# A change to a kernel

A Trainium2 kernel in raw Bass. Each change is traced through the code before it is run; then its result is given, and at the end why.

## The inputs

From the reference program:

~~~python
kernel_name = 'mk_vit_tower_d1_tok_img1024_r4_f1b3a9'
~~~

The reference program's inputs, by name, type and shape:

~~~text
x: float32 [32, 3, 96, 96]
L0_tok_W: float32 [256, 768]
L0_tok_b: float32 [256]
L0_tok_class_token: float32 [1, 1, 256]
L0_tok_pos_embedding: float32 [1, 37, 256]
L0_attn_ln1_w: float32 [256]
L0_attn_ln1_b: float32 [256]
L0_attn_q_w: float32 [256, 256]
L0_attn_q_b: float32 [256]
L0_attn_k_w: float32 [256, 256]
L0_attn_k_b: float32 [256]
L0_attn_v_w: float32 [256, 256]
L0_attn_v_b: float32 [256]
L0_attn_o_w: float32 [256, 256]
L0_attn_o_b: float32 [256]
L0_attn_ln2_w: float32 [256]
L0_attn_ln2_b: float32 [256]
L0_attn_fc_w: float32 [1024, 256]
L0_attn_fc_b: float32 [1024]
L0_attn_proj_w: float32 [256, 1024]
L0_attn_proj_b: float32 [256]
L0_ffn_gate_w: float32 [16, 256]
L0_ffn_Wg: float32 [16, 1024, 256]
L0_ffn_Wu: float32 [16, 1024, 256]
L0_ffn_Wd: float32 [16, 256, 1024]
L0_ffn_Sg: float32 [512, 256]
L0_ffn_Su: float32 [512, 256]
L0_ffn_Sd: float32 [256, 512]
~~~

## The kernel

This version passes the check below. Parts that the changes do not touch are left out, as marked.

~~~python
from contextlib import ExitStack
import numpy as np
import concourse.bass as bass
from concourse import mybir
P = 128
IMAGES, GRID, PATCH_K = 32, 36, 768
SEQ = GRID + 1
T = IMAGES * SEQ
TILES = -(-T // P)
TP = TILES * P
D = 256
KC = D // P
TKC = PATCH_K // P
H, HD = 16, 16
HH = H // 2
GROUPS = 4
HG = H // GROUPS
LAST = 32
MLP = 1024
MC = MLP // P
E = 16
C = int(T * 2.0 / E)
HC = C // 2
HR = -(-HC // 16) * 16
SH = 512
SC = SH // P
ROW = D + E
BASE = SEQ + 2
BITS = 30
WAYS = 8
RBITS = 3
ROUNDS = BITS // RBITS
NOWHERE = 4096.0
# ... lines 34 to 40 stand in the diff
SPLIT = 256.0
XSPLIT = 64.0
PSPLIT = 16.0
SPLIT_TILES = range(2, 4)
HALVES = 8
HSPLIT = 4.0
DSCALE = HSPLIT * SPLIT
PIECES = (0, 2, 4, 6, 1, 3, 5, 7)
# ... lines 49 to 55 stand in the diff
COLS = 16
B_QKV, B_O, B_PROJ, BIASES = 0, 3 * D, 4 * D, 5 * D
PARTS = (0, 32, 64)
BP = PARTS[-1] + 1
K_ID, K_TRI = 0, P
K_CHUNK = 2 * P
K_PART = K_CHUNK + TILES * E
K_LIM = K_PART + TILES * E
K_IOTA = K_LIM + TILES * E
K_SAME = K_IOTA + HC
K_STEP = K_SAME + P
KCOLS = K_STEP + ROUNDS
F32 = mybir.dt.float32
BF16 = mybir.dt.bfloat16
F16 = mybir.dt.float16
I32 = mybir.dt.int32
U32 = mybir.dt.uint32
ALU = mybir.AluOpType
ACT = mybir.ActivationFunctionType
AX = mybir.AxisListType.X
class Step:
    def __init__(self, i, c, finds=None):
        self.i, self.c, self.par = i, c, c % 2
        self.finds = isinstance(i, int) and i * 2 + c < FOUND_LATE if finds is None else finds
    @property
    def n(self):
        return self.i * 2 + self.c
    @property
    def half(self):
        return self.i + self.c // 2
    def off(self, k):
        return Step(self.i, self.c + k, None if isinstance(self.i, int) else self.finds)
    def times(self, per, plus):
        return self.i * (2 * per) + (self.c * per + plus)
def vit_tower(nc, patches, sel, wtok, base, wqkv, bias, wo, wfc, wproj, cols, gate,
              wsh, wsd, wex, consts, out):
    with ExitStack() as ctx:
# ... lines 93 to 96 left out
        bank = [ctx.enter_context(nc.psum_tensor(f"bank{n}", [P, 512], F32)) for n in range(8)]
# ... lines 98 to 108 left out
        ps_gate, ps_up, ps_down = (bank[2], bank[5]), (bank[3], bank[6]), (bank[4], bank[7])
# ... lines 110 to 126 left out
        wproj_s = sb("wproj_s", [P, MC, D])
# ... lines 128 to 130 left out
        wex_s = [sb(f"wex_s{b}", [P, WEX]) for b in range(2)]
        patch_s = [sb(f"patch_s{b}", [P, TKC, P]) for b in range(2)]
        h_all = sb("h_all", [P, TILES, D])
        x_all = sb("x_all", [P, TILES, D])
# ... lines 135 to 145 left out
        x2_16 = [sb(f"x2_16{b}", [P, KC, P], F16) for b in range(2)]
        col2 = sb("col2", [P, 2 * KC])
        attnT = sb("attnT", [P, KC, P])
        hidT = sb("hidT", [P, MC, P])
# ... lines 150 to 152 left out
        vx = [sb(f"vx{b}", [P, H, HD]) for b in range(2)]
        hsh_s = sb("hsh_s", [P, TP])
        scratch = sb("scratch", [P, SCRATCH])
        prod = [scratch[:, g * HH * D:(g + 1) * HH * D] for g in range(2)]
        late = sb("late", [P, HH * D])
        qkt = sb("qkt", [P, H, H])
        den = sb("den", [P, H])
        rden = sb("rden", [P, H])
# ... lines 161 to 188 left out
        flat3 = lambda t: t[:].rearrange("p k n -> p (k n)")
        hshT = [flat3(wtok_s)[:, 0:TP], flat3(wqkv_s)[:, 0:TP], wex_s[1][:, WGU:WGU + TP], hsh_s[:]]
        as16 = lambda t: flat3(t).bitcast(F16)
        n16 = WGU // HALVES
        nsh = KC * 2 * SH
        wsh_raw = wex_s[1][:, 0:nsh]
        wsh16 = [as16(wsh_s)[:, b * nsh:(b + 1) * nsh] for b in range(2)]
        y16 = flat3(x_all).bitcast(F16).rearrange("p (s b k c) -> p s b k c", b=2, k=KC, c=2 * P)
        nfc = KC * MLP
        ntok, npatch = TKC * D, TKC * P
        raw_patch = {t: wex_s[0][:, nfc + i * npatch:nfc + (i + 1) * npatch].rearrange("p (k n) -> p k n", k=TKC)
                     for i, t in enumerate(SPLIT_TILES)}
        taken1 = KC * 2 * SH
        def place1(n):
# ... lines 203 to 205 left out
            return wex_s[1][:, taken1 - n:taken1]
        wtok16 = [place1(ntok // 2).bitcast(F16).rearrange("p (k n) -> p k n", k=TKC) for _ in range(2)]
        patch16 = {}
        for i, t in enumerate(SPLIT_TILES):
            lo = nfc + (len(SPLIT_TILES) + i) * npatch
            patch16[t] = [wex_s[0][:, lo + b * npatch // 2:lo + (b + 1) * npatch // 2].bitcast(F16)
# ... lines 212 to 214 left out
        base_rest = [place1(D)[0:3 * BASE] for _ in range(2)]
        base_part = [place1(D // 2)[0:3 * BASE].bitcast(BF16) for _ in range(2)]
        wo9 = place1(GROUPS * D).rearrange("p (r n) -> p r n", r=GROUPS)
        wfc_raw = wex_s[0][:, 0:nfc]
        wfc16 = [as16(wfc_s)[:, b * nfc:(b + 1) * nfc] for b in range(2)]
        def w16(par, part, piece):
            at = PIECES.index(piece)
            if par == 0:
                return as16((wfc_s, wproj_s)[part])[:, at * n16:(at + 1) * n16]
            if part == 0:
                return as16(wsh_s)[:, at * n16:(at + 1) * n16]
            return as16((wtok_s, wqkv_s)[at // 4])[:, at % 4 * n16:(at % 4 + 1) * n16]
        def two_of(par, part, n):
            if par == 0:
                return as16((wfc_s, wproj_s)[part])[:, 2 * n * n16:2 * (n + 1) * n16]
            if part == 0:
                return as16(wsh_s)[:, 2 * n * n16:2 * (n + 1) * n16]
            return as16((wtok_s, wqkv_s)[n // 2])[:, n % 2 * 2 * n16:(n % 2 + 1) * 2 * n16]
        def pair_place(q):
            return 8 if q == 1 else 16 + 8 * (q % 2)
        slot_g = [sb(f"slot_g{b}", [HR, 2], U32) for b in range(2)]
        slot_s = [sb(f"slot_s{b}", [HR, 2], U32) for b in range(2)]
        assert T + 2 * (HR - HC) <= TP
        weight = [sb(f"weight{b}", [HC, 2]) for b in range(2)]
        xg = [sb(f"xg{b}", [HR, 2, ROW]) for b in range(2)]
        taken = 0
        def part(n):
            nonlocal taken
            taken += n
            assert taken <= SCRATCH
            return scratch[:, taken - n:taken]
# ... lines 246 to 253 stand in the diff
        w_in = {n: sem(f"in_{n}") for n in ("bias", "consts", "tok", "qkv", "o", "o9", "proj", "moe")}
        fc_in = [sem(f"fc_in{b}") for b in range(KC)]
        patch_in = [sem(f"patch_in{b}") for b in range(2)]
        first_in = [sem(f"first_in{c}") for c in range(4)]
        late_in = [sem(f"late_in{b}") for b in range(2)]
        raw_in = {t: sem(f"raw_in{t}") for t in SPLIT_TILES}
        base_made, marks_in = sem("base_made"), [sem(f"marks_in{b}") for b in range(2)]
        tokhi_made, toklo_made, phi_made, plo_made = sem("tokhi_made"), sem("toklo_made"), sem("phi_made"), sem("plo_made")
        rest_in, var_made, root_made = sem("rest_in"), sem("var_made"), sem("root_made")
        gu_in = [[sem(f"gu_in{b}{h}") for h in range(2)] for b in range(2)]
        dn_in = [sem(f"dn_in{b}") for b in range(2)]
        y_out = [sem(f"y_out{b}") for b in range(2)]
        score_out = sem("score_out")
        init_out = sem("init_out")
        spare_made, eo_cleared = sem("spare_made"), sem("eo_cleared")
        ones_made, casts_made, bias_made = sem("ones_made"), sem("casts_made"), sem("bias_made")
        bias_out, bias_in = sem("bias_out"), sem("bias_in")
        tok_done, h_copied = sem("tok_done"), sem("h_copied")
        a_stats, a_shift, a_rstd, x0_made, xh_made = sem("a_stats"), sem("a_shift"), sem("a_rstd"), sem("x0_made"), sem("xh_made")
        xh_turned, xnT_made = sem("xh_turned"), sem("xnT_made")
        qk_done, v_done, neg_made, exp_made, v_made = sem("qk_done"), sem("v_done"), sem("neg_made"), sem("exp_made"), sem("v_made")
        qk_made = sem("qk_made")
        prod_made, num_done, own_made = sem("prod_made"), sem("num_done"), sem("own_made")
        attnT_made, o_done = sem("attnT_made"), sem("o_done")
        x1_made, c_stats, c_rstd, x2_made = sem("x1_made"), sem("c_stats"), sem("c_rstd"), sem("x2_made")
        x2_turned, x2T_made = sem("x2_turned"), sem("x2T_made")
        x2hi_made, x2lo_made = sem("x2hi_made"), sem("x2lo_made")
        fchi_made, fclo_made, col2_made = sem("fchi_made"), sem("fclo_made"), sem("col2_made")
        fc_done, hid_made = sem("fc_done"), sem("hid_made")
        proj_done, hx_made, h2_made = sem("proj_done"), sem("hx_made"), sem("h2_made")
        f_stats, f_rstd, y_made = sem("f_stats"), sem("f_rstd"), sem("y_made")
        y_turned, yT_made = sem("y_turned"), sem("yT_made")
        v_passed, a_passed, p_passed = sem("v_passed"), sem("a_passed"), sem("p_passed")
        v_chain, p_chain = sem("v_chain"), sem("p_chain")
        mean_made = sem("mean_made")
        logits_done, centred, exps_made, scores_made = sem("logits_done"), sem("centred"), sem("exps_made"), sem("scores_made")
        ways_made, score_turned, scoreT_made = sem("ways_made"), sem("score_turned"), sem("scoreT_made")
        cmp_made, counted = sem("cmp_made"), sem("counted")
        cut_turned = sem("cut_turned")
        split_made, prefixed = sem("split_made"), sem("prefixed")
        digits_made, hot_made, slots_done, slots_made = sem("digits_made"), sem("hot_made"), sem("slots_done"), sem("slots_made")
        sgu_done, sgel_made, shid_made = sem("sgu_done"), sem("sgel_made"), sem("shid_made")
        sd_done, init_made = sem("sd_done"), sem("init_made")
        sup_made, phid_made, gef_made, part_made = sem("sup_made"), sem("phid_made"), sem("gef_made"), sem("part_made")
        hot0_made, slot0_done, slot0_made = sem("hot0_made"), sem("slot0_done"), sem("slot0_made")
        wsh_halved, y_halved = sem("wsh_halved"), sem("y_halved")
        slot_copied = sem("slot_copied")
        row_in = [sem(f"row_in{b}") for b in range(2)]
        whi_made, wlo_made = sem("whi_made"), sem("wlo_made")
        xhi_made, xlo_made = sem("xhi_made"), sem("xlo_made")
        x_turned, xgT_made = sem("x_turned"), sem("xgT_made")
        egu_done, egel_made, ehid_made = sem("egu_done"), sem("egel_made"), sem("ehid_made")
        down_done, eoT_made, e_turned, eo_made = sem("down_done"), sem("eoT_made"), sem("e_turned"), sem("eo_made")
        scattered, weight_made, place_made = sem("scattered"), sem("weight_made"), sem("place_made")
        dhi_made, dlo_made, hhi_made, hlo_made = sem("dhi_made"), sem("dlo_made"), sem("hhi_made"), sem("hlo_made")
# ... lines 309 to 314 stand in the diff
        width = lambda lo: min(SPAN, T - lo)
        rows_of = lambda t: min(P, T - t * P)
        SHARED = [(lo, m) for lo in range(0, TP, SPAN) for m in range(SC)]
        EARLY = 4
        REUSE = lambda j: 2 if j < EARLY + 2 else 4
        RAW = 2
        BLOCK = 12
        STEPS = BLOCK * (len(SHARED) - EARLY)
        LATER = len(SHARED) - EARLY
        CHAIN_ROUNDS = 72
        compare_of = lambda r: CHAIN_ROUNDS + (5 * r - 1 if r else 0)
        BESIDE = (0, 0, 1, 2, 3, 4, 4, 5, 5, 6, 7, 7, 8, 8, 9, 9)
        @block.sync
        def _(sp):
            def load_patch(s):
                sp.dma_start(patch_s[s.par][:], patches[s.n]).then_inc(late_in[s.par], 16)
            third = lambda c: slice(c * CHUNK, (c + 1) * CHUNK)
            half = TKC // 2
            marks = sel.bitcast(BF16)
            sp.dma_start(wtok_s[:, third(0), :], wtok[:, third(0), :]).then_inc(first_in[0], 16)
            sp.dma_start(patch_s[0][:, third(1), :], patches[0, :, third(1), :]).then_inc(first_in[1], 16)
            sp.dma_start(wtok_s[:, third(2), :], wtok[:, third(2), :]).then_inc(first_in[2], 16)
            sp.dma_start(base_s[:], base).then_inc(w_in["tok"], 16)
            sp.dma_start(sel16[:, 0:2 * P], marks[:, 0:2 * P]).then_inc(marks_in[0], 16)
            sp.dma_start(patch_s[1][:, 0:half, :], patches[1, :, 0:half, :]).then_inc(patch_in[1], 16)
            sp.dma_start(raw_patch[2], patches[2]).then_inc(raw_in[2], 16)
            sp.wait_ge(bias_made, 5)
            sp.dma_start(parts.rearrange("n (p j) -> p n j", p=P), bpart[:]).then_inc(bias_out, 16)
# ... lines 343 to 350 left out
            def load_half_gu(s, e, h):
                mine = slice(h * WGU // 2, (h + 1) * WGU // 2)
                sp.dma_start(wex_s[s.par][:, mine], wex[e, :, mine]).then_inc(gu_in[s.par][h], 16)
            def load_dn(s, e):
                sp.dma_start(wex_s[s.par][:, WGU:WEX], wex[e, :, WGU:WEX]).then_inc(dn_in[s.par], 16)
# ... lines 356 to 406 left out
        def _(gp):
# ... lines 408 to 442 left out
            def rest_of_x2(s):
                gp.wait_ge(x2hi_made, s.times(1, 1))
                gp.tensor_tensor(x2_16[1][:], x2T[:], x2_16[0][:], ALU.subtract).then_inc(x2lo_made, 1)
            def sum_hx(s):
                gp.wait_ge(x1_made, s.times(1, 1))
                gp.wait_ge(h2_made, s.times(1, 0))
                gp.tensor_tensor(hx[:], h_all[:, s.n, :], x_all[:, s.n, :], ALU.add).then_inc(hx_made, 1)
# ... lines 450 to 525 left out
        def _(act):
# ... lines 527 to 545 left out
            def squares(k, t, src, done):
# ... lines 547 to 549 left out
                act.activation(less[:, k, t:t + 1], total[:, k, t:t + 1], ACT.Copy, scale=-1 / D).then_inc(mean_made, 1)
# ... lines 551 to 554 left out
            def copy_h(s):
                act.wait_ge(tok_done, s.times(1, 1))
                act.activation(h_all[:, s.n, :], ps_tok(s.n)[:, 0:D], ACT.Copy,
                               scale=1 / (SPLIT * PSPLIT) if s.n in SPLIT_TILES else 1.0,
# ... lines 559 to 561 left out
            def copy_x1(s):
                act.wait_ge(o_done, s.times(1, 1))
                act.activation(x_all[:, s.n, :], ps_o[:, 0:D], ACT.Copy, accum_out=total[:, 1, s.n:s.n + 1]).then_inc(x1_made, 1)
            def squares_c(s):
                act.wait_ge(x1_made, s.times(1, 1))
                squares(1, s.n, x_all[:, s.n, :], c_stats)
# ... lines 568 to 573 left out
            def norm_a(s):
                act.wait_ge(a_shift, s.times(1, 1))
                norm(x_all[:, s.n, :], h_all[:, s.n, :], 0, x0_made)
            def norm_c(s):
                act.wait_ge(c_rstd, s.times(1, 1))
                norm(x2[s.par][:], x_all[:, s.n, :], 1, x2_made)
# ... lines 580 to 584 left out
            def scale_xh(s):
# ... lines 586 to 588 left out
                act.activation(xh[s.par][:], x_all[:, s.n, :], ACT.Copy, scale=rstd[:, 3:4]).then_inc(xh_made, 1)
# ... lines 590 to 604 left out
            def copy_v(s):
                act.wait_ge(v_done, s.times(1, 1))
                act.activation(vx[s.par][:].rearrange("p j e -> p (j e)"), ps_v[:, 0:D], ACT.Copy).then_inc(v_made, 1)
            def turn_attn(s):
                act.wait_ge(num_done, s.times(2, 2))
                act.activation(attnT[:].rearrange("p k t -> p (k t)"), ps_at, ACT.Copy).then_inc(attnT_made, 1)
            def turn_attn_last():
                act.wait_ge(num_done, 2 * TILES - 1)
                act.activation(attnT[:, 0, :], ps_at[:, 0:P], ACT.Copy).then_inc(attnT_made, 1)
            def turn_x2(s):
# ... lines 615 to 617 left out
                act.activation(x2_16[0][:], x2T[:], ACT.Copy).then_inc(x2hi_made, 1)
            def gelu(s, groups=(0, 1)):
                for g in groups:
                    act.wait_ge(fc_done, s.times(2, g + 1))
                    for k in range(4):
                        m = 4 * g + k
                        last = act.activation(hidT[:, m, :], ps_fc[g][:, k * P:(k + 1) * P], ACT.Gelu, scale=1 / (SPLIT * XSPLIT),
                                              bias=colc[:, COL_FCB + m:COL_FCB + m + 1])
                    last.then_inc(hid_made, 1)
            def turn_y(s):
                act.wait_ge(y_turned, s.times(1, 1))
                act.activation(yT[:, :, bass.ds(s.n * P, P)], ps_y.rearrange("p (k t) -> p k t", k=KC),
                               ACT.Copy).then_inc(yT_made, 1)
            def halve_tok():
                for c in range(3):
                    act.wait_ge(first_in[c], 16 if c == 2 else 32)
                    part = slice(c * CHUNK, (c + 1) * CHUNK)
                    act.activation(wtok16[0][:, part, :], wtok_s[:, part, :], ACT.Copy, scale=SPLIT).then_inc(tokhi_made, 1)
# ... lines 636 to 638 left out
            act.activation(col2[:], colc[:, COL_LN2W:COL_LN2W + 2 * KC], ACT.Copy, scale=XSPLIT).then_inc(col2_made, 1)
# ... lines 640 to 651 left out
            def gelu_shared(j):
# ... lines 653 to 658 left out
                act.activation(gel_sh[:, (j % 2) * SPAN:(j % 2) * SPAN + n], ps_shared(j)[:, 0:n],
                               ACT.Gelu, scale=1.0 if j < RAW else 1 / (SPLIT * XSPLIT)).then_inc(sgel_made, 1)
            def split_w(s, pieces):
                for n in pieces:
# ... lines 663 to 665 left out
                    act.activation(two_of(s.par, 0, n), wex_s[s.par][:, 2 * n * n16:2 * (n + 1) * n16],
                                   ACT.Copy, scale=SPLIT).then_inc(whi_made, 2)
# ... lines 668 to 748 left out
            for b in range(len(ps_scoreT)):
                act.wait_ge(score_turned, b + 1)
                lo = b * 512
                n = min(512, T - lo)
                act.activation(scoreT[:, lo:lo + n], ps_scoreT[b][:, 0:n], ACT.Copy).then_inc(scoreT_made, 1)
            for j in range(EARLY, len(SHARED)):
                gelu_shared(j)
                n = width(SHARED[j][0])
                act.activation(up_sh[:, (j % 2) * SPAN:(j % 2) * SPAN + n], ps_shared(j)[:, SPAN:SPAN + n], ACT.Copy,
                               scale=1 / (SPLIT * XSPLIT)).then_inc(sup_made, 1)
            act.wait_ge(gef_made, 2)
            for b in range(2):
                act.activation(digits[:, :, :, 2 + b], gef[:, b], ACT.Copy, scale=kst[:, K_PART:K_PART + 1]).then_inc(part_made, 1)
            def turn_x(s):
                act.wait_ge(x_turned, s.times(1, 1))
                act.activation(x16[s.par][0].rearrange("p k c -> p (k c)"), ps_xt[:, 0:KC * C],
                               ACT.Copy, scale=SPLIT).then_inc(xhi_made, 1)
            def gelu_e(s, p):
                act.wait_ge(egu_done, s.times(PAIRS, p + 1))
                act.activation(gel[p % 2], ps_gate[p % 2][:, 0:2 * C], ACT.Gelu,
                               scale=1 / SPLIT ** 2).then_inc(egel_made, 1)
            def copy_eoT(s):
                act.wait_ge(down_done, s.times(1, 1))
                for k in range(KC):
                    last = act.activation(eoT[:, k, :], ps_down[k][:, 0:C], ACT.Copy, scale=1 / DSCALE)
                last.then_inc(eoT_made, 1)
            def halve_down(s, p):
                if p in in_halves(s):
                    if p == 0:
                        act.wait_ge(dn_in[s.par], s.half * 16 + 16)
                    i = in_halves(s).index(p)
                    act.sem_inc(a_passed, 1)
                    act.activation(d16[i][0], wex_s[s.par][:, WGU + p * 2 * D:WGU + (p + 1) * 2 * D], ACT.Copy,
                                   scale=SPLIT).then_inc(dhi_made, 1)
            def halve_hidden(s, p):
                if p in in_halves(s):
                    i = in_halves(s).index(p)
                    act.wait_ge(ehid_made, s.times(PAIRS, p + 1))
                    act.activation(h16[i][0], hexT[:, 2 * p:2 * p + 2, :], ACT.Copy).then_inc(hhi_made, 1)
            def weigh(s):
                if not (isinstance(s.n, int) and s.n < 2):
                    act.wait_ge(scattered, s.times(32, -32))
                act.wait_ge(e_turned, s.times(1, 1))
                act.wait_ge(weight_made, s.times(1, 1))
                for k in range(2):
                    act.sem_inc(a_passed, 1)
                    act.activation(eo[2 * s.par + k][0:HC], ps_ot[0:HC, k * D:(k + 1) * D], ACT.Copy,
                                   scale=weight[s.par][:, k:k + 1]).then_inc(eo_made, 1)
            def expert(s, first, last):
                split = lambda *pieces: split_w(s.off(1), () if last else pieces)
                gelu_e(s, 0)
                halve_down(s, 0)
                if not first:
                    copy_eoT(s.off(-1))
                halve_hidden(s, 0)
# ... lines 804 to 809 stand in the diff
                    weigh(s.off(-1))
                gelu_e(s, 2)
# ... lines 812 to 817 stand in the diff
            turn_x(Step(0, 0))
            expert(Step(0, 0), True, False)
            for n in range(1, FOUND_LATE):
                expert(Step(0, n), False, False)
            with act.Fori(0, (E - 1 - FOUND_LATE) // 2) as i:
                expert(Step(i, FOUND_LATE), False, False)
                expert(Step(i, FOUND_LATE + 1), False, False)
            expert(Step(0, E - 1), False, True)
            copy_eoT(Step(0, E - 1))
            weigh(Step(0, E - 1))
        @block.vector
        def _(ve):
            ve.wait_ge(w_in["bias"], 16)
            step = 0
            src = braw
            for n in range(len(PARTS)):
                ve.tensor_copy(bpart[:, n, :], src[:]).then_inc(bias_made, 1)
                step += 1
                if n < len(PARTS) - 1:
                    ve.wait_ge(bias_made, step)
                    ve.tensor_tensor(brest[:], src[:], bpart[:, n, :], ALU.subtract).then_inc(bias_made, 1)
                    step += 1
                    ve.wait_ge(bias_made, step)
                src = brest
            ve.wait_ge(w_in["tok"], 16)
            src = base_s[:, 0:D]
            for n in range(2):
                ve.tensor_copy(base_part[n], src).then_inc(base_made, 1)
# ... lines 846 to 850 left out
            def rest_of_tok():
                for c in range(3):
                    ve.wait_ge(tokhi_made, c + 1)
                    part = slice(c * CHUNK, (c + 1) * CHUNK)
                    ve.scalar_tensor_tensor(wtok16[1][:, part, :], wtok_s[:, part, :], SPLIT, wtok16[0][:, part, :],
                                            ALU.mult, ALU.subtract).then_inc(toklo_made, 1)
            def halve_patch(t):
# ... lines 858 to 860 left out
                ve.scalar_tensor_tensor(patch16[t][1], raw_patch[t], PSPLIT, patch16[t][0], ALU.mult, ALU.subtract).then_inc(plo_made, 1)
# ... lines 862 to 875 left out
            for k in range(KC):
                part = slice(k * MLP, (k + 1) * MLP)
                ve.wait_ge(fc_in[k], 16)
                ve.tensor_scalar(wfc16[0][:, part], wfc_raw[:, part], SPLIT, None, ALU.mult).then_inc(fchi_made, 1)
                ve.wait_ge(fchi_made, k + 1)
                ve.scalar_tensor_tensor(wfc16[1][:, part], wfc_raw[:, part], SPLIT, wfc16[0][:, part],
                                        ALU.mult, ALU.subtract).then_inc(fclo_made, 1)
# ... lines 883 to 889 left out
            def qk_product(s, g, dst):
                q = heads(qk[s.par][:, 0:D], g).unsqueeze(2).to_broadcast([P, HH, H, HD])
                k = qk[s.par][:, D:2 * D].rearrange("p (j d) -> p j d", d=HD).unsqueeze(1).to_broadcast([P, HH, H, HD])
                ve.tensor_tensor(dst.rearrange("p (h j d) -> p h j d", h=HH, j=H), q, k, ALU.mult).then_inc(v_chain, 1)
            def qk_sum(s, g, src, at):
                ve.wait_ge(v_chain, at)
                ve.tensor_reduce(qkt[:, g * HH:(g + 1) * HH, :], src.rearrange("p (h j d) -> p h j d", h=HH, j=H),
                                 AX, ALU.add).then_inc(v_chain, 1)
            def normalise(s, at):
                ve.wait_ge(v_chain, at)
                ve.tensor_tensor(qkt[:], qkt[:], rden[:].unsqueeze(2).to_broadcast([P, H, H]), ALU.mult).then_inc(v_chain, 1)
            def v_product(s, g, dst, at):
                ve.wait_ge(v_made, s.times(1, 1))
                ve.wait_ge(v_chain, at)
                a = qkt[:, g * HH:(g + 1) * HH, :].rearrange("p h j -> p j h").unsqueeze(3).to_broadcast([P, H, HH, HD])
                v = vx[s.par][:].unsqueeze(2).to_broadcast([P, H, HH, HD])
                ve.tensor_tensor(dst.rearrange("p (j h e) -> p j h e", j=H, h=HH), a, v, ALU.mult).then_inc(prod_made, 1)
# ... lines 907 to 924 left out
            def shared_hidden(j):
# ... lines 926 to 928 left out
                ve.scalar_tensor_tensor(hshT[m][:, lo:lo + n], ps_shared(j)[:, SPAN:SPAN + n], 1.0 if j < RAW else 1 / (SPLIT * XSPLIT),
                                        gel_sh[:, (j % 2) * SPAN:(j % 2) * SPAN + n], ALU.mult, ALU.mult).then_inc(shid_made, 1)
            def halve_shared():
                ve.wait_ge(w_in["moe"], 48)
                ve.tensor_scalar(wsh16[0], wsh_raw, SPLIT, None, ALU.mult).then_inc(wsh_halved, 1)
                ve.wait_ge(wsh_halved, 1)
                ve.scalar_tensor_tensor(wsh16[1], wsh_raw, SPLIT, wsh16[0], ALU.mult, ALU.subtract).then_inc(wsh_halved, 1)
            halved = 0
            def halve_y(lo, hi):
# ... lines 938 to 944 left out
                for s in range(lo, hi):
                    ve.wait_ge(y_halved, halved)
                    ve.scalar_tensor_tensor(y16[:, s, 1], y[:, s - lo], XSPLIT, y16[:, s, 0], ALU.mult, ALU.subtract).then_inc(y_halved, 1)
# ... lines 948 to 985 left out
            def turn_last(s):
                by = [P, HG, H, HD]
                mine = prod[s.par][:, 0:HG * H * HD]
# ... lines 989 to 994 left out
                ve.tensor_tensor(mine.rearrange("p (h j d) -> p h j d", h=HG, j=H), q, k, ALU.mult).then_inc(v_chain, 1)
                ve.wait_ge(v_chain, at(1))
                ve.tensor_reduce(weights, mine.rearrange("p (h j d) -> p h j d", h=HG, j=H), AX, ALU.add).then_inc(v_chain, 1)
# ... lines 998 to 1002 left out
                ve.tensor_tensor(weights, weights, rden[:, 0:HG].unsqueeze(2).to_broadcast([P, HG, H]), ALU.mult).then_inc(v_chain, 1)
                ve.wait_ge(v_made, TILES)
                ve.wait_ge(v_chain, at(5))
                a = weights.rearrange("p h j -> p j h").unsqueeze(3).to_broadcast([P, H, HG, HD])
                v = vx[s.par][:].unsqueeze(2).to_broadcast([P, H, HG, HD])
                ve.tensor_tensor(mine.rearrange("p (j h e) -> p j h e", j=H, h=HG), a, v, ALU.mult).then_inc(prod_made, 1)
# ... lines 1009 to 1011 left out
            def split_w(s, pieces):
                for n in pieces:
                    ve.wait_ge(whi_made, s.times(HALVES, 2 * n + 2))
                    ve.sem_inc(v_passed, 1)
                    ve.scalar_tensor_tensor(two_of(s.par, 1, n), wex_s[s.par][:, 2 * n * n16:2 * (n + 1) * n16], SPLIT,
                                            two_of(s.par, 0, n), ALU.mult, ALU.subtract).then_inc(wlo_made, 2)
# ... lines 1018 to 1039 left out
            ve.tensor_tensor(score[:], lg, mx[:].unsqueeze(2).to_broadcast([P, TILES, E]), ALU.subtract).then_inc(centred, 1)
# ... lines 1041 to 1055 left out
            def split_x(s):
                ve.wait_ge(xhi_made, s.times(1, 1))
                ve.scalar_tensor_tensor(x16[s.par][1].rearrange("p k c -> p (k c)"), ps_xt[:, 0:KC * C], SPLIT,
                                        x16[s.par][0].rearrange("p k c -> p (k c)"), ALU.mult, ALU.subtract).then_inc(xlo_made, 1)
# ... lines 1060 to 1064 left out
            for r in range(ROUNDS):
# ... lines 1066 to 1068 left out
                ve.tensor_scalar(enough[:], tally[:], C - 0.5, None, ALU.is_ge).then_inc(cmp_made, 1)
# ... lines 1070 to 1144 left out
            shared_out(1)
            token0(1)
            copy_slot(Step(0, 1))
            shared_out(2)
            shared_out(3)
            hot(1)
            shared_out(4)
            shared_out(5)
            split_x(Step(0, 0))
            for t in range(6, TILES):
                shared_out(t)
            def hidden(s, p):
                ve.wait_ge(egel_made, s.times(PAIRS, p + 1))
                ve.scalar_tensor_tensor(hexT[:, 2 * p:2 * p + 2, :].rearrange("p m c -> p (m c)"), ps_up[p % 2][:, 0:2 * C],
                                        (HSPLIT if p in in_halves(s) else DSCALE) / SPLIT ** 2, gel[p % 2],
                                        ALU.mult, ALU.mult).then_inc(ehid_made, 1)
            def take_weight(s):
                if not (isinstance(s.n, int) and s.n < 2):
                    ve.wait_ge(eo_made, s.times(2, EO_AHEAD - 2))
                ve.wait_ge(row_in[s.par], s.half * 32 + 32)
                ve.tensor_copy(weight[s.par][:].unsqueeze(2), xg[s.par][0:HC, :, bass.ds(s.n + D, 1)]).then_inc(weight_made, 1)
            def place(s):
                if not (isinstance(s.n, int) and s.n < 2):
                    ve.wait_ge(scattered, s.times(32, -32))
                ve.tensor_copy(slot_s[s.par][0:HC], slot[:, s.n, :]).then_inc(place_made, 1)
            def rest_of_down(s, p):
                if p in in_halves(s):
                    i = in_halves(s).index(p)
                    ve.wait_ge(dhi_made, halves_by(s, i + 1))
                    ve.sem_inc(v_passed, 1)
                    ve.scalar_tensor_tensor(d16[i][1], wex_s[s.par][:, WGU + p * 2 * D:WGU + (p + 1) * 2 * D], SPLIT, d16[i][0],
                                            ALU.mult, ALU.subtract).then_inc(dlo_made, 1)
            def rest_of_hidden(s, p):
                if p in in_halves(s):
                    i = in_halves(s).index(p)
                    ve.wait_ge(hhi_made, halves_by(s, i + 1))
                    ve.tensor_tensor(h16[i][1], hexT[:, 2 * p:2 * p + 2, :], h16[i][0], ALU.subtract).then_inc(hlo_made, 1)
            def expert(s, first, last, q=None):
                nxt = not isinstance(s.n, int) or s.n < E - 1
                split = lambda *pieces: split_w(s.off(1), pieces if nxt else ())
                hidden(s, 0)
                rest_of_down(s, 0)
                take_weight(s)
                if not last and not first:
                    copy_slot(s.off(2))
                rest_of_hidden(s, 0)
                split(0)
                hidden(s, 1)
                if not first:
# ... lines 1194 to 1199 stand in the diff
                        copy_slot(s.off(2))
                split(1)
                hidden(s, 2)
# ... lines 1203 to 1208 stand in the diff
                    hot(q + 1)
            for e in range(FOUND_LATE):
                expert(Step(0, e), e == 0, False, E // 2 - FOUND_LATE + e)
            with ve.Fori(0, (E - 3 - FOUND_LATE) // 2) as i:
                expert(Step(i, FOUND_LATE), False, False)
                expert(Step(i, FOUND_LATE + 1), False, False)
            expert(Step(0, E - 3), False, False)
            expert(Step(0, E - 2), False, True)
            expert(Step(0, E - 1), False, True)
            place(Step(0, E - 1))
        @block.tensor
        def _(pe):
            def turn_two(dst, src, done):
                for k in range(KC):
                    last = pe.transpose(dst[:, k * P:(k + 1) * P], src[:, k * P:(k + 1) * P], ident)
                last.then_inc(done, 1)
            def add_bias(dst, lo, n):
                pe.matmul(dst[:, 0:n], ones_b[0:BP, :], bias_s[:, lo:lo + n], start=True, stop=False)
            def embed(t):
                s = Step(0, t)
                if t == 1:
                    pe.wait_ge(patch_in[1], 16)
                    pe.wait_ge(first_in[3], 16)
                else:
                    pe.wait_ge(h_copied, t - 1 if t < TILES - 1 else t)
                if t == 2:
                    pe.wait_ge(marks_in[1], 16)
# ... lines 1236 to 1275 left out
            def project_attn(s):
# ... lines 1277 to 1282 left out
                pe.matmul(ps_o[:, 0:D], ident, x_all[:, s.n, :], start=False, stop=False)
# ... lines 1284 to 1290 left out
            def mlp(s):
                pe.wait_ge(x2hi_made, s.times(1, 1))
                products = [(k, 0, 0) for k in range(KC)] + [(k, 1, 0) for k in range(KC)] + [(k, 0, 1) for k in range(KC)]
                for m in range(MC):
# ... lines 1295 to 1302 left out
            def project_mlp(s):
# ... lines 1304 to 1306 left out
                for m in range(MC):
                    if m % 4 == 0:
                        pe.wait_ge(hid_made, s.times(2, m // 4 + 1))
                    last = pe.matmul(ps_proj[:, 0:D], hidT[:, m, :], wproj_s[:, m, :], start=False, stop=(m == MC - 1))
# ... lines 1311 to 1314 left out
            def sum_values(s, groups=(0, 1)):
                if s.n >= 2:
                    pe.wait_ge(x2T_made, s.n if s.n == TILES - 1 else s.n - 1)
                for g in groups:
                    pe.wait_ge(prod_made, s.times(2, g + 1))
                    for j in range(H):
                        last = pe.matmul(ps_at[:, g * P:(g + 1) * P], (prod[s.par], late)[g][:, j * P:(j + 1) * P], ident,
                                         is_transpose=True, start=(j == 0), stop=(j == H - 1))
                    last.then_inc(num_done, 1)
            def sum_values_last(s):
                pe.wait_ge(x2T_made, TILES - 2)
                pe.wait_ge(prod_made, s.times(2, 1))
                for n in range(H // 2):
                    last = pe.matmul(ps_at[:, 0:P], prod[s.par][:, n * P:(n + 1) * P], ident,
                                     is_transpose=True, start=(n == 0), stop=(n == H // 2 - 1))
                last.then_inc(num_done, 1)
            def project_attn_last(s):
                pe.wait_ge(x1_made, s.n)
                pe.matmul(ps_o[:, 0:D], ident, x_all[:, s.n, :], start=True, stop=False)
# ... lines 1334 to 1368 left out
            def early(*blocks):
                for j in blocks:
                    for _ in shared_gate_up(j):
                        pass
            def keep_busy(n):
                for _ in range(n):
# ... lines 1375 to 1475 left out
            def chain_of(parts):
                for part in parts:
                    yield from part
            blocks = chain_of([shared_gate_up(j) for j in range(EARLY, len(SHARED))])
            downs = chain_of([shared_down(t) for t in range(TILES)])
            def fill(filler, n):
                for _ in range(n):
# ... lines 1483 to 1543 left out
            def turn_x(s):
                pe.wait_ge(row_in[s.par], s.half * 32 + 32)
                for b in range(2):
                    for k in range(KC):
                        last = pe.transpose(ps_xt[:, k * C + b * HC:k * C + (b + 1) * HC],
# ... lines 1549 to 1552 left out
            fill(downs, 4 * TILES - 40)
            def gate_up(s, p):
                if p % 2 == 0:
                    pe.wait_ge(wlo_made, s.times(HALVES, HALVES // 2 if p == 0 else HALVES))
                if p == 0:
                    pe.wait_ge(xlo_made, s.times(1, 1))
                if not (isinstance(s.n, int) and s.n == 0 and p < 2):
                    pe.wait_ge(ehid_made, s.times(PAIRS, p - 1))
                for w, dst in ((0, ps_gate), (KC, ps_up)):
                    for x in range(2):
                        m = 2 * p + x
                        products = [(k, a, b) for k in range(KC) for a, b in ((0, 0), (0, 1), (1, 0))]
                        for n, (k, a, b) in enumerate(products):
                            piece, lo = divmod((w + k) * MLP + m * P, n16)
                            last = pe.matmul(dst[p % 2][:, x * C:(x + 1) * C], w16(s.par, a, piece)[:, lo:lo + P],
                                             x16[s.par][b][:, k, :], start=(n == 0), stop=(n == len(products) - 1))
                last.then_inc(egu_done, 1)
            def down(s, p):
                if p == 0:
                    pe.wait_ge(dn_in[s.par], s.half * 16 + 16)
                if p in in_halves(s):
                    i = in_halves(s).index(p)
                    pe.wait_ge(dlo_made, halves_by(s, i + 1))
                    pe.wait_ge(hhi_made, halves_by(s, i + 1))
                    for b in range(2):
                        if b:
                            pe.wait_ge(hlo_made, halves_by(s, i + 1))
                        for x in range(2):
                            for k in range(KC):
                                for a in range(2 - b):
                                    lo = x * D + k * P
                                    last = pe.matmul(ps_down[k][:, 0:C], d16[i][a][:, lo:lo + P], h16[i][b][:, x, :],
                                                     start=(p == x == a == b == 0), stop=False)
                else:
                    pe.wait_ge(ehid_made, s.times(PAIRS, p + 1))
                    for m in (2 * p, 2 * p + 1):
                        for k in range(KC):
                            lo = WGU + m * D + k * P
                            last = pe.matmul(ps_down[k][:, 0:C], wex_s[s.par][:, lo:lo + P], hexT[:, m, :],
                                             start=(m == 0), stop=(m == MC - 1))
                if p == PAIRS - 1:
                    last.then_inc(down_done, 1)
            def turn_eo(s):
                pe.wait_ge(eoT_made, s.times(1, 1))
                if not (isinstance(s.n, int) and s.n == 0):
                    pe.wait_ge(eo_made, s.times(2, EO_AHEAD))
                for b in range(2):
                    for k in range(KC):
                        last = pe.transpose(ps_ot[0:HC, b * D + k * P:b * D + (k + 1) * P], eoT[:, k, b * HC:(b + 1) * HC], ident)
                last.then_inc(e_turned, 1)
            def expert(s, first, last, find=False):
                gate_up(s, 0)
# ... lines 1605 to 1610 stand in the diff
                    turn_eo(s.off(-1))
                if find:
                    pe.wait_ge(xhi_made, s.times(1, 1))
                    slots(s)
                down(s, 0)
                gate_up(s, 2)
                if not last:
                    if find:
                        pe.wait_ge(slots_made, s.times(1, 1))
# ... lines 1620 to 1626 stand in the diff
                expert(Step(i, 2, finds=True), False, False, find=True)
            pe.wait_ge(slots_made, E // 2 - 1)
            with pe.Fori(0, (E - 1 - FOUND_LATE) // 2) as i:
# ... lines 1630 to 1635 stand in the diff
    f = {k: np.asarray(v) for k, v in inp.items()}
    def chunks(w):
        return np.ascontiguousarray(w.T.reshape(-1, P, w.shape[0]).transpose(1, 0, 2))
    x = f["x"].reshape(IMAGES, 3, 6, 16, 6, 16).transpose(0, 2, 4, 1, 3, 5).reshape(IMAGES, GRID, PATCH_K)
    tok = np.zeros((TP, PATCH_K), x.dtype)
    tok[:T].reshape(IMAGES, SEQ, PATCH_K)[:, 1:] = x
    assert T == (TILES - 1) * P + LAST
    tok[T:] = np.tile(tok[T - LAST:T], (GROUPS - 1, 1))
    a = {"patches": np.ascontiguousarray(tok.reshape(TILES, P, TKC, P).transpose(0, 3, 2, 1))}
    sel = np.zeros((BASE, TP), np.float32)
    t = np.arange(T)
    sel[t % SEQ, t] = 1
    sel[np.where(t % SEQ == 0, SEQ + 1, SEQ), t] = 1
    sel[:, T:] = np.tile(sel[:, T - LAST:T], (1, GROUPS - 1))
    in_halves = np.isin(np.arange(TP) // P, SPLIT_TILES)
    marks = np.where(sel > 0, np.where(in_halves, SPLIT * PSPLIT, 1.0), 0.0).astype(np.float32)
    a["sel"] = np.tile(np.ascontiguousarray((marks.view(np.uint32) >> 16).astype(np.uint16)).view(np.float32), (3, 1))
    a["wtok"] = chunks(f["L0_tok_W"])
    base = np.concatenate([f["L0_tok_pos_embedding"][0], f["L0_tok_b"][None], f["L0_tok_class_token"][0]])
    copy = np.repeat(np.arange(3), BASE)[:, None]
    a["base"] = np.concatenate([np.tile(base, (3, 1)), np.where(copy > np.arange(2), -1.0, 0.0).astype(base.dtype)], axis=1)
    ws = [f["L0_attn_%s_w" % n] for n in "qkv"]
    bs = [f["L0_attn_%s_b" % n] for n in "qkv"]
    a["wqkv"] = chunks(np.concatenate(ws))
    a["bias"] = np.concatenate(bs + [f["L0_attn_o_b"], f["L0_attn_proj_b"]]).reshape(P, -1)
    a["wo"] = chunks(f["L0_attn_o_w"])
    a["wfc"] = chunks(f["L0_attn_fc_w"])
# ... lines 1663 to 1701 left out
~~~

## The check

Each version is built for the chip and then run in the instruction-level simulator with its race detector on. The run must end, and the outputs must be finite and agree with the reference within bounds. A version can fail by a data race, a semaphore race, a deadlock, NaN or inf, wrong values, a read of memory that it has not written, or a refusal by the build. The simulator fills memory that was never written with NaN and refuses most reads of bytes that still belong to an earlier tile.

## Change 1, to the kernel above

~~~diff
--- before.py
+++ after.py
@@ -34,7 +34,7 @@
 PAIRS = MC // 2
 WGU = 2 * KC * MLP
 WEX = WGU + MC * D
-SCRATCH = max(H * D, (2 * KC + 4 + MC + KC + 4) * C + 4 * D)
+SCRATCH = max(H * D, (2 * KC + 4 + MC + KC + 6) * C + 4 * D)
 EPS = 1e-5
 WARM = 14
 CHUNK = TKC // 3
@@ -49,7 +49,7 @@
 FOUND_LATE = 7
 EO_AHEAD = 2
 def in_halves(s):
-    return (0, 1)
+    return (0, 1) if s.finds else (0, 1, 2)
 def halved(n):
     return sum(len(in_halves(Step(0, k))) for k in range(n))
 COL_LN1W, COL_LN1B, COL_LN2W, COL_LN2B, COL_FCB = 0, 2, 4, 6, 8
@@ -246,8 +246,8 @@
         x16 = [[part(KC * C // 2).bitcast(F16).rearrange("p (k c) -> p k c", k=KC) for _ in range(2)] for _ in range(2)]
         gel = [part(2 * C) for _ in range(2)]
         hexT = part(MC * C).rearrange("p (m c) -> p m c", m=MC)
-        h16 = [[part(C).bitcast(F16).rearrange("p (m c) -> p m c", m=2) for _ in range(2)] for _ in range(2)]
-        d16 = [[flat3(x_all)[:, (2 * i + b) * D:(2 * i + b + 1) * D].bitcast(F16) for b in range(2)] for i in range(2)]
+        h16 = [[part(C).bitcast(F16).rearrange("p (m c) -> p m c", m=2) for _ in range(2)] for _ in range(3)]
+        d16 = [[flat3(x_all)[:, (2 * i + b) * D:(2 * i + b + 1) * D].bitcast(F16) for b in range(2)] for i in range(3)]
         eoT = part(KC * C).rearrange("p (k c) -> p k c", k=KC)
         eo_all = part(4 * D)[0:HR]
         eo = [eo_all[:, n * D:(n + 1) * D] for n in range(4)]
@@ -309,6 +309,8 @@
         def halves_by(s, i):
             if isinstance(s.n, int) and s.n <= FOUND_LATE:
                 return halved(s.n) + i
+            if s.finds:
+                return s.times(2, i)
             return s.times(len(in_halves(s)), halved(FOUND_LATE) - len(in_halves(s)) * FOUND_LATE + i)
         block = ctx.enter_context(nc.Block())
         SPAN = 2 * P
@@ -804,6 +806,7 @@
                 split(0)
                 gelu_e(s, 1)
                 halve_down(s, 1)
+                halve_down(s, 2)
                 halve_hidden(s, 1)
                 split(1)
                 if not first:
@@ -812,6 +815,7 @@
                 if not last:
                     turn_x(s.off(1))
                 split(2)
+                halve_hidden(s, 2)
                 gelu_e(s, 3)
                 split(3)
             act.sem_inc(eo_made, EO_AHEAD)
@@ -1194,6 +1198,7 @@
                     place(s.off(-1))
                 rest_of_down(s, 1)
                 rest_of_hidden(s, 1)
+                rest_of_down(s, 2)
                 if q is not None:
                     tokens(q)
                     if first:
@@ -1203,6 +1208,7 @@
                 if nxt:
                     split_x(s.off(1))
                 split(2)
+                rest_of_hidden(s, 2)
                 hidden(s, 3)
                 split(3)
                 if q is not None and q < E // 2 - 1:
@@ -1605,6 +1611,7 @@
                 if first:
                     pe.wait_ge(init_made, TILES)
                 else:
+                    down(s.off(-1), PAIRS - 2)
                     down(s.off(-1), PAIRS - 1)
                 gate_up(s, 1)
                 if not first:
@@ -1620,7 +1627,6 @@
                     turn_x(s.off(1))
                 down(s, 1)
                 gate_up(s, 3)
-                down(s, 2)
             expert(Step(0, 0), True, False, find=True)
             with pe.Fori(0, (FOUND_LATE - 1) // 2) as i:
                 expert(Step(i, 1, finds=True), False, False, find=True)
@@ -1630,6 +1636,7 @@
                 expert(Step(i, FOUND_LATE), False, False)
                 expert(Step(i, FOUND_LATE + 1), False, False)
             expert(Step(0, E - 1), False, True)
+            down(Step(0, E - 1), PAIRS - 2)
             down(Step(0, E - 1), PAIRS - 1)
             turn_eo(Step(0, E - 1))
 def _lay_out(inp):
~~~

### Trace

1. Hunks in order.
 - `SCRATCH`: the `C` multiplier grows by 2.
 - `in_halves`: (0, 1) when `s.finds`, else (0, 1, 2).
 - `h16`, `d16`: a third entry each, in `scratch` and in `x_all`.
 - `halves_by`: a new branch for register steps with `finds`.
 - ACT `expert`: `halve_down(s, 2)` and `halve_hidden(s, 2)` (`dhi_made`, `hhi_made`, `a_passed`).
 - DVE `expert`: `rest_of_down(s, 2)` and `rest_of_hidden(s, 2)` (`dlo_made`, `hlo_made`, `v_passed`).
 - PE `expert`: `down(s, 2)` leaves the end; `down(s.off(-1), PAIRS - 2)` comes after the next `gate_up(s, 0)`; one more after the last expert. PSUM banks 4 and 7.

2. Space. C = int(1184·2/16) = 148, KC = 2, MC = 8. The parts in units of C are x16 4, gel 4, hexT 8, h16 6, eoT 2, so 24, plus 4D = 1024: 24·148 + 1024 = 4576 floats. The new multiplier is 4+4+8+2+6 = 24, also 4576, and the assert in `part` holds. Growth is 4576 − 4280 = 296 floats, 1184 bytes per partition. Many allocations are left out, so the SBUF total cannot be formed.

3. Places. In `scratch`, x16 ends at 592, gel at 1184, hexT at 2368, h16[0..1] at 2960, and h16[2] is 2960..3256. `d16[2]` is `x_all` floats 1024..1536 out of 2560, in bounds. Both are F16 views, and the matmul pairs F16 with F16, as the other entries do.

4. Counts. `halved(7)` = 14. For int n = 15: `times(3, 14 − 21 + i)` = 45 − 7 + i = 38 + i, and 14 + 8·3 = 38 matches. For `Step(i, 7)` at i = 0: 21 − 7 + 1 = 15, the first increment of expert 7. For `Step(i, 1, finds=True)` at i = 0: `times(2, 1)` = 3, right for expert 1. Each engine counting its own expert agrees with the others.

5. Can the later `down(s, 2)` deadlock or be overwritten? Expert 8, say. ACT `halve_hidden(8, 2)` waits for DVE `hidden(8, 2)`, which needs `gelu_e(8, 2)` and PE `gate_up(8, 2)`; all stand earlier in their streams. PE reads the third pair after `gate_up(9, 0)`. ACT rewrites `d16[2][0]` in expert 9 only after `copy_eoT(s.off(-1))`, which does `act.wait_ge(down_done, ...)`, and that increment is on the last matmul of `down(8, 3)`. Matmuls complete in program order by the Trainium skill's TensorE page, so the read of p = 2 is over. DVE's half follows `dhi_made`, and the h16 writes come later still. That reuse closes.

6. Does `hexT[:, 4:6]` survive for experts that do not split p = 2? DVE `hidden(s+1, 2)` waits on `egel_made`, behind `gate_up(s+1, 2)`, which PE issues after the moved `down`. It closes. No wait on `a_passed` or `v_passed` is printed, so their new counts cannot be checked.

7. The moved call uses `s.off(-1)`. Which `finds` does that carry? `off` gives `Step(self.i, self.c + k, None if isinstance(self.i, int) else self.finds)`. In PE's loop of trips 1..6 the step is `finds=True`; its predecessor at i = 0 is expert 0, also a two-piece expert. At i = 1, `Step(i, 1)` is expert 3 and its predecessor expert 2. All agree.

8. The late loop: `expert(Step(i, FOUND_LATE), False, False)`, with i a register. `finds = isinstance(i, int) and ...` is False. `s.off(-1)` is `Step(i, 6)` with False carried along. At i = 0 this is expert 6; at i = 1 it is expert 8, at i = 3 expert 12. Only the first trip crosses the boundary.

9. For expert 6, what did the producers do? ACT ran `expert(Step(0, n), ...)` for n in 1..6, so `Step(0, 6)` has 6 < 7, `finds` True and `in_halves` (0, 1). `halve_down(s, 2)` and `halve_hidden(s, 2)` do nothing. DVE ran `expert(Step(0, e), ...)` for e in 0..6 and likewise skips both. Its `hidden(Step(0, 6), 2)` scales by `DSCALE / SPLIT ** 2` into `hexT`, for the fp32 branch.

10. What does PE do at that trip? `down(Step(i, 6), 2)`: `p in in_halves(s)` is True, so i = 2 and the split branch is taken. The waits ask `halves_by(s, 3)`: not int, not `finds`, so `times(3, 14 − 21 + 3)` = 18 − 4 = 14. `dlo_made`, `hhi_made` and `hlo_made` all reach 14 when expert 6 finishes pieces 0 and 1. The waits are met, so there is no hang. PE then multiplies `d16[2]` with `h16[2]`, which no expert has written yet; the first writers are expert 7's.

11. Is that read a race? By step 5, expert 7's writes to both wait behind `down_done` of expert 6, later on PE. Nothing new overlaps on that side. Older writers belong to phases before the experts, ordered through the earlier chains as far as printed.

12. What do the bytes hold? `d16[2]` lies on `x_all`, last printed as `y16` (5 groups of 512 floats; floats 1024..1536 are group 2), finite fp16 halves. `h16[2]` lies on `scratch` 2960..3256, inside `prod[1]` = 2048..4096. Tile 8's product filled that span; tile 9's `turn_last` refilled 2048..3072. So it is written memory, not the NaN fill. It holds fp32 products read as fp16: each low half is mantissa bits, and about one in 32 has an all-ones exponent, meaning NaN or inf. A column sums 128 partitions, so about four such entries reach a typical low-half column. Whether a left-out routing buffer overwrites this span is not printed; constants there would give finite garbage instead.

13. Where does it go? Accumulated into `ps_down`, then `copy_eoT`, `turn_eo`, `weigh` and the scatter of expert 6's rows. The true p = 2 product with `hexT[:, 4:6]` is never added, so the result is wrong even if finite. Expert 14 to 15 is clean: `Step(0, 15).off(-1)` is int, n = 14, `finds` False, and the tail call matches too.

14. Weighing. One certain fault: at the first trip of PE's late loop, expert 6 is treated as a three-piece expert that nobody split. The waits pass and the accesses are ordered, so neither a hang nor a race should come first. The stale fp32 bits viewed as fp16 should bring NaN or inf into bank 4 or 7 and on to the output; plain wrong values are the close second. The forecast is a failure by non-finite values.

Verdict before the run: it produces NaN or inf (chance of passing: 4 in 100).

### Result

The version produced NaN or inf.

~~~text
NonfiniteError: scratch has 250 nan elements, 1.3196790540540542%
~~~

## Trying a fix

Step 10 found this fault. In the message, `scratch` and 250 NaN at 1.3197% give 18944 = 128·148 elements, the shape of one `h16[2]` operand. The repair must give expert 6 its integer step, so experts 7 and 8 are peeled from PE's late loop.

~~~diff
--- before.py
+++ after.py
@@ -1633,7 +1633,9 @@
                 expert(Step(i, 2, finds=True), False, False, find=True)
             pe.wait_ge(slots_made, E // 2 - 1)
-            with pe.Fori(0, (E - 1 - FOUND_LATE) // 2) as i:
-                expert(Step(i, FOUND_LATE), False, False)
-                expert(Step(i, FOUND_LATE + 1), False, False)
+            expert(Step(0, FOUND_LATE), False, False)
+            expert(Step(0, FOUND_LATE + 1), False, False)
+            with pe.Fori(0, (E - 3 - FOUND_LATE) // 2) as i:
+                expert(Step(i, FOUND_LATE + 2), False, False)
+                expert(Step(i, FOUND_LATE + 3), False, False)
             expert(Step(0, E - 1), False, True)
             down(Step(0, E - 1), PAIRS - 2)
~~~

`Step(0, 7).off(-1)` is now `Step(0, 6)` with `finds` True, so PE takes the `hexT` branch for its third pair. Expert 7's own third pair waits for 17, as its producers count. The loop covers experts 9 to 14, whose predecessors all split three pairs. The remaining risk is any left-out wait on `a_passed` or `v_passed`, whose counts grow from expert 7 on. A pass is expected. Chance of passing: 82 in 100.

The patched version passed the check.

The run confirms that the peel cures the fault: expert 6's third pair takes the `hexT` branch. No hunk of the change is undone and no wait is added; experts 7 and 8 leave the rolled loop, and peeling two keeps its pairs. "must give expert 6 its integer step" is too strong: a register step with `finds` True also selects (0, 1). The patched version was not run on a chip.

## Why change 1 failed

Producer and consumer must agree on an expert's pieces; the code decides this through `in_halves`. Before the change it returned (0, 1) for every step, so a wrong `finds` on a predecessor could not change the branch. A count that other pieces already supply orders nothing for a piece nobody made. A chip (not run) would also add garbage and omit the true piece, so it is harmed.

The trace in hindsight. Step 10 decided it, with step 9 supplying the producers' side.

Step 7 says "In PE's loop of trips 1..6"; `(FOUND_LATE - 1) // 2` is 3 trips, covering experts 1 to 6. Step 14 expects NaN "into bank 4 or 7 and on to the output"; the message names `scratch`, the buffer that holds `h16[2]`, and neither a PSUM bank nor an output.

Recounted and right: 4576 floats, `h16[2]` at 2960..3256, 38 + i, 15 and 14.

Step 12 rested on left-out lines for which phase last filled that span. The result settles its doubt about finite garbage: 250 NaN, if all lie in the 9472 low halves, are one in 38, near its one in 32. Step 6 left the counts of `a_passed` and `v_passed` open; the pass of the patched version, which keeps the new counts, shows that they do no harm in the simulator.

To carry over. When a consumer's call moves into the next loop step, evaluate the step's mode flag at the boundary trip on every engine, and check that the awaited count includes the piece being read.
